# Layer-1 visit scheduling in the fused two-layer GNN kernel: finer node units, up to two visits per step, and a new PSUM layout for visit results

A Trainium2 kernel in raw Bass, reviewed for correctness before it was run.

## The reference

~~~python
import numpy as np
import jax
import jax.numpy as jnp
def _softmax(x, axis=-1):
    return jax.nn.softmax(x, axis=axis)
def _gelu(x):
    return jax.nn.gelu(x, approximate=True)
def _silu(x):
    return jax.nn.silu(x)
def _sigmoid(x):
    return jax.nn.sigmoid(x)
def _layernorm(x, axis=-1, eps=1e-05):
    m = jnp.mean(x, axis=axis, keepdims=True)
    v = jnp.var(x, axis=axis, keepdims=True)
    return (x - m) / jnp.sqrt(v + eps)
def _scatter_add(tgt, idx, src, axis=0):
    return tgt.at[idx].add(src)
def _segment_sum(src, seg, n):
    return jax.ops.segment_sum(src, seg, n)
kernel_name = 'mk_gnn_resnorm_d2_gnn_r8_77a32c'
def setup_inputs(seed: int=0):
    np.random.seed(seed)
    _w = jnp.asarray
    def _rec_inputs():
        import jax
        import jax.numpy as jnp
        _gk = jax.random.key(seed)
        x = -0.000202 + 1 * jax.random.normal(jax.random.fold_in(_gk, 1), (6250, 128), jnp.float32)
        src = jax.random.randint(jax.random.fold_in(_gk, 2), (200000,), 0, 6250, jnp.int32)
        dst = jax.random.randint(jax.random.fold_in(_gk, 3), (200000,), 0, 6250, jnp.int32)
        _o = jnp.argsort(dst, stable=True)
        src = src[_o]
        dst = dst[_o]
        edge_attr_128 = -4.21973e-05 + 0.999841 * jax.random.normal(jax.random.fold_in(_gk, 11), (200000, 128), jnp.float32)
        return (x, src, dst, edge_attr_128)
    x, src, dst, edge_attr_128 = _rec_inputs()
    def _L0_gnn_setup():
        import jax, jax.numpy as jnp
        import numpy as np
        HIDDEN = 128
        N_NODES = 6250
        N_EDGES = 75000
        EPS = 1e-05
        def _linear_params(key, fan_in, fan_out):
            kw, kb = jax.random.split(key)
            bound = 1.0 / np.sqrt(fan_in)
            W = jax.random.uniform(kw, (fan_in, fan_out), jnp.float32, -bound, bound)
            b = jax.random.uniform(kb, (fan_out,), jnp.float32, -bound, bound)
            return (W, b)
        def _mlp2(x, W1, b1, W2, b2):
            h = jax.nn.silu(x @ W1 + b1)
            return h @ W2 + b2
        def _layernorm(x, gamma, beta):
            mu = jnp.mean(x, axis=-1, keepdims=True)
            var = jnp.mean(jnp.square(x - mu), axis=-1, keepdims=True)
            return (x - mu) * jax.lax.rsqrt(var + EPS) * gamma + beta
        key = jax.random.key(seed)
        ks = jax.random.split(key, 8)
        h_node = jax.random.normal(ks[0], (N_NODES, HIDDEN), jnp.float32)
        h_edge = jax.random.normal(ks[1], (N_EDGES, HIDDEN), jnp.float32)
        edge_index = jax.random.randint(ks[2], (2, N_EDGES), 0, N_NODES, jnp.int64 if jax.config.jax_enable_x64 else jnp.int32)
        msg_W1, msg_b1 = _linear_params(ks[3], 3 * HIDDEN, HIDDEN)
        msg_W2, msg_b2 = _linear_params(ks[4], HIDDEN, HIDDEN)
        upd_W1, upd_b1 = _linear_params(ks[5], 2 * HIDDEN, HIDDEN)
        upd_W2, upd_b2 = _linear_params(ks[6], HIDDEN, HIDDEN)
        ln_gamma = jnp.ones((HIDDEN,), jnp.float32)
        ln_beta = jnp.zeros((HIDDEN,), jnp.float32)
        return {'h_node': h_node, 'h_edge': h_edge, 'edge_index': edge_index, 'msg_W1': msg_W1, 'msg_b1': msg_b1, 'msg_W2': msg_W2, 'msg_b2': msg_b2, 'upd_W1': upd_W1, 'upd_b1': upd_b1, 'upd_W2': upd_W2, 'upd_b2': upd_b2, 'ln_gamma': ln_gamma, 'ln_beta': ln_beta}
    _L0_gnn_all = _L0_gnn_setup()
    _L0_gnn_in = {k: v for k, v in _L0_gnn_all.items() if k in ('msg_W1', 'msg_b1', 'msg_W2', 'msg_b2', 'upd_W1', 'upd_b1', 'upd_W2', 'upd_b2', 'ln_gamma', 'ln_beta')}
    del _L0_gnn_all
    def _L1_gnn_setup():
        import jax, jax.numpy as jnp
        import numpy as np
        N_NODES = 6250
        N_EDGES = 100000
        D = 128
        key = jax.random.key(seed)
        k1, k2, k3, k4 = jax.random.split(key, 4)
        node_feat = jax.random.normal(k1, (N_NODES, D), dtype=jnp.float32)
        edge_index = jax.random.randint(k2, (2, N_EDGES), 0, N_NODES, dtype=jnp.int32)
        W1 = jax.random.normal(k3, (2 * D, D), dtype=jnp.float32) * (1.0 / np.sqrt(2 * D))
        b1 = jnp.zeros((D,), dtype=jnp.float32)
        W2 = jax.random.normal(k4, (D, D), dtype=jnp.float32) * (1.0 / np.sqrt(D))
        b2 = jnp.zeros((D,), dtype=jnp.float32)
        return {'node_feat': node_feat, 'edge_index': edge_index, 'W1': W1, 'b1': b1, 'W2': W2, 'b2': b2}
    _L1_gnn_all = _L1_gnn_setup()
    _L1_gnn_in = {k: v for k, v in _L1_gnn_all.items() if k in ('W1', 'b1', 'W2', 'b2')}
    del _L1_gnn_all
    return {'x': x, 'src': src, 'dst': dst, 'edge_attr_128': edge_attr_128, 'L0_gnn_msg_W1': _L0_gnn_in['msg_W1'], 'L0_gnn_msg_b1': _L0_gnn_in['msg_b1'], 'L0_gnn_msg_W2': _L0_gnn_in['msg_W2'], 'L0_gnn_msg_b2': _L0_gnn_in['msg_b2'], 'L0_gnn_upd_W1': _L0_gnn_in['upd_W1'], 'L0_gnn_upd_b1': _L0_gnn_in['upd_b1'], 'L0_gnn_upd_W2': _L0_gnn_in['upd_W2'], 'L0_gnn_upd_b2': _L0_gnn_in['upd_b2'], 'L0_gnn_ln_gamma': _L0_gnn_in['ln_gamma'], 'L0_gnn_ln_beta': _L0_gnn_in['ln_beta'], 'L1_gnn_W1': _L1_gnn_in['W1'], 'L1_gnn_b1': _L1_gnn_in['b1'], 'L1_gnn_W2': _L1_gnn_in['W2'], 'L1_gnn_b2': _L1_gnn_in['b2']}
def reference(x, src, dst, edge_attr_128, L0_gnn_msg_W1, L0_gnn_msg_b1, L0_gnn_msg_W2, L0_gnn_msg_b2, L0_gnn_upd_W1, L0_gnn_upd_b1, L0_gnn_upd_W2, L0_gnn_upd_b2, L0_gnn_ln_gamma, L0_gnn_ln_beta, L1_gnn_W1, L1_gnn_b1, L1_gnn_W2, L1_gnn_b2):
    import jax
    import jax.numpy as jnp
    def _L0_gnn_ref(h_node, h_edge, edge_index, msg_W1, msg_b1, msg_W2, msg_b2, upd_W1, upd_b1, upd_W2, upd_b2, ln_gamma, ln_beta):
        import jax, jax.numpy as jnp
        import numpy as np
        HIDDEN = 128
        N_NODES = 6250
        N_EDGES = 75000
        EPS = 1e-05
        def _linear_params(key, fan_in, fan_out):
            kw, kb = jax.random.split(key)
            bound = 1.0 / np.sqrt(fan_in)
            W = jax.random.uniform(kw, (fan_in, fan_out), jnp.float32, -bound, bound)
            b = jax.random.uniform(kb, (fan_out,), jnp.float32, -bound, bound)
            return (W, b)
        def _mlp2(x, W1, b1, W2, b2):
            h = jax.nn.silu(x @ W1 + b1)
            return h @ W2 + b2
        def _layernorm(x, gamma, beta):
            mu = jnp.mean(x, axis=-1, keepdims=True)
            var = jnp.mean(jnp.square(x - mu), axis=-1, keepdims=True)
            return (x - mu) * jax.lax.rsqrt(var + EPS) * gamma + beta
        src, dst = (edge_index[0], edge_index[1])
        m_in = jnp.concatenate([h_node[src], h_node[dst], h_edge], axis=-1)
        m = _mlp2(m_in, msg_W1, msg_b1, msg_W2, msg_b2)
        agg = jax.ops.segment_sum(m, dst, num_segments=h_node.shape[0])
        h_new = _mlp2(jnp.concatenate([h_node, agg], axis=-1), upd_W1, upd_b1, upd_W2, upd_b2)
        return _layernorm(h_node + h_new, ln_gamma, ln_beta)
    def _L1_gnn_ref(node_feat, edge_index, W1, b1, W2, b2):
        import jax, jax.numpy as jnp
        import numpy as np
        N_NODES = 6250
        N_EDGES = 100000
        D = 128
        src, dst = (edge_index[0], edge_index[1])
        n = node_feat.shape[0]
        msgs = node_feat[src]
        agg = jax.ops.segment_sum(msgs, dst, num_segments=n)
        deg = jax.ops.segment_sum(jnp.ones_like(dst, dtype=node_feat.dtype), dst, num_segments=n)
        agg = agg / jnp.maximum(deg, 1.0)[:, None]
        h = jnp.concatenate([node_feat, agg], axis=-1)
        h = jax.nn.relu(h @ W1 + b1)
        h = jax.nn.relu(h @ W2 + b2)
        return h
    edge_index = jnp.stack([src, dst])
    x = _layernorm(x + _L0_gnn_ref(x, edge_attr_128, edge_index, L0_gnn_msg_W1, L0_gnn_msg_b1, L0_gnn_msg_W2, L0_gnn_msg_b2, L0_gnn_upd_W1, L0_gnn_upd_b1, L0_gnn_upd_W2, L0_gnn_upd_b2, L0_gnn_ln_gamma, L0_gnn_ln_beta), axis=-1)
    x = _layernorm(x + _L1_gnn_ref(x, edge_index, L1_gnn_W1, L1_gnn_b1, L1_gnn_W2, L1_gnn_b2), axis=-1)
    return x
_drawn_inputs = setup_inputs
def setup_inputs(seed=0):
    import zlib
    import numpy as np
    out = dict(_drawn_inputs(seed))
    spreads = {'L0_gnn_ln_gamma': (1.0, 0.2),
     'L0_gnn_ln_beta': (0.0, 0.1),
     'L1_gnn_b1': (0.0, 0.1),
     'L1_gnn_b2': (0.0, 0.1)}
    factors = {'L0_gnn_upd_b1': 8.0}
    for name, (base, spread) in spreads.items():
        noise = np.random.default_rng([zlib.crc32(name.encode()), seed]).standard_normal(out[name].shape)
        drawn = base * np.exp(spread * noise) if base else spread * noise
        out[name] = jnp.asarray(drawn.astype(out[name].dtype))
    for name, factor in factors.items():
        out[name] = (out[name] * factor).astype(out[name].dtype)
    return out
~~~

## The kernel before

This version passed the check below.

Parts that the change does not touch are left out, as marked.

~~~python
import numpy as np
import concourse.bass as bass
from concourse import mybir
from contextlib import ExitStack
F32, BF16, F16, I32 = mybir.dt.float32, mybir.dt.bfloat16, mybir.dt.float16, mybir.dt.int32
ALU = mybir.AluOpType
ACT = mybir.ActivationFunctionType
AX = mybir.AxisListType
N_NODES, N_EDGES, D = 6250, 200000, 128
P = 128
QT, GQ = 4, 7
GT = QT * GQ
GE = GT * P
GROUPS = -(-N_EDGES // GE)
TILES = GROUPS * GT
QUADS = GROUPS * GQ
EP = TILES * P
NB = -(-N_NODES // P)
NP_ = NB * P
NW = NP_ + P
SPREAD = -(-(EP - N_EDGES) // (NP_ - N_NODES))
W0 = 20
WIN = [(0, 10), (2, 10), (5, 12), (8, 12)]
AB = 25
A2 = 2 * AB
ROFF = [A2 * sum(w for _, w in WIN[:j]) for j in range(QT)]
RCOLS = ROFF[-1] + A2 * WIN[-1][1]
GW = 120
WN = 40
LR, LC = 3, 44
KR = 5
NLO = [max(0, 16 * q - 10) for q in range(GQ)]
KQ = 3 * WN
CQ, RE = 2, 3
CE = CQ * QT * P
UB, LAST_B = 4, 46
SLACK = 40
U_LEN = 9
VB, RA, RT, LEAD, AHEAD = 14, 4, 12, 4, 10
NQ = -(-(-(-N_EDGES // P)) // QT)
FULL = -(-N_EDGES // P)
LASTQ = P - W0
CLEARED = 96
CH = 7
CHUNKS = NB // CH
PARTS = [(0, 13), (13, 25), (25, 37), (37, NB)]
CN = CH * P
HN = CN // 2
SW = D + 1
SWP = 132
EPS = 1e-5
SKIP = 8192
def plan_units():
    units, lo = [], 0
    while lo < LAST_B:
        hi = min(lo + UB, LAST_B)
        units.append((lo, hi, -(-(P * hi + SLACK) // 112) * GQ + 1))
        lo = hi
    return units + [(LAST_B, NB, QUADS)]
def plan_visits(units):
    done, visits, s = [0] * GROUPS, [], 0
    while sum(done) < GROUPS * NB:
        ready = max([hi for lo, hi, s0 in units if s0 + U_LEN <= s], default=0)
        best = None
        for d in range(GROUPS):
            if s < (d + 1) * GQ + GQ + 2 or ready < NB and 112 * d + SLACK + GW > P * ready:
                continue
            n = min(ready - done[d], VB)
            if n > 0 and (n >= 8 or s >= QUADS - 2 * GQ) and (best is None or n > best[0] and ready < NB):
                best = (n, d)
        if best:
            n, d = best
            visits.append((s, d, done[d], done[d] + n))
            done[d] += n
        s += 1
    return visits
UNITS = plan_units()
VISITS = plan_visits(UNITS)
LAST_UNITS = [(lo, min(lo + UB, NB)) for lo in range(0, NB, UB)]
def plan_last():
    at = []
    for lo, hi in LAST_UNITS:
        s = max(s for s, d, b0, b1 in VISITS if 112 * d - SLACK < P * hi) + 2
        at.append(max(s, at[-1] + 1 if at else 0))
    return at
LAST_AT = plan_last()
L_LEN = 8
ENDQ = LAST_AT[-1] + L_LEN + 1
UNIT_AT = {s0 + k: (u, k) for u, (lo, hi, s0) in enumerate(UNITS) for k in range(-4, U_LEN + 1)}
VISIT_AT = {s: i for i, (s, d, lo, hi) in enumerate(VISITS)}
LAST_VISIT = [max(i for i, (s, d, b0, b1) in enumerate(VISITS) if 112 * d - SLACK < P * hi) for lo, hi in LAST_UNITS]
def plan_slots():
    slots, used, before, rounds, late = [], {}, [], [], 0
    for i, (s, d, lo, hi) in enumerate(VISITS):
        r = i % RA
        if s >= QUADS + LEAD:
            r, late = late % RT, late + 1
        slots.append(r)
        before.append(used[r][-1] if r in used else None)
        used.setdefault(r, []).append(i)
        rounds.append(len(used[r]))
    return slots, before, rounds
SLOT, BEFORE, ROUND = plan_slots()
def plan_loads():
    at, last = {}, 0
    for i, (s, d, lo, hi) in enumerate(VISITS):
        last = max(last, s - (AHEAD if s >= QUADS + AHEAD + LEAD else LEAD))
        at.setdefault(last, []).append(i)
    return at
LOADS_AT = plan_loads()
def changes_of_sums():
    n, at = 0, {}
    for s in range(ENDQ):
        if s % GQ == 0 and 0 < s <= QUADS:
            n += 1
            at["sums", s // GQ - 1] = n
        if s - 1 in VISIT_AT:
            n += 1
            at["visit", VISIT_AT[s - 1]] = n
        if UNIT_AT.get(s, (0, 0))[1] == 1:
            n += 1
            at["zero", UNIT_AT[s][0]] = n
    return at
CHANGE = changes_of_sums()
def bass_gnn_two_layers(nc, x_nm, xT, eT, src_pt, dst_pt, src_row, dst_row, dst_first, dst_last,
                        mW1, mb1, mW2, mb2, uW1, ub1, uW2, ub2, gamma, beta, W1, b1, W2, b2, out,
                        force_general=False):
    def dram(name, shape, dt):
        return nc.dram_tensor(name, shape, dt).ap()
    P_d = dram("P_d", (NP_, D), F32)
    Q_d = dram("Q_d", (NW, 3 * D), BF16)
    rel_d = dram("rel_d", (EP,), BF16)
    A_d = dram("A_d", (GROUPS, P, NB * P), BF16)
    acc_d = dram("acc_d", (NW, SWP), F32)
    x1_d = dram("x1_d", (NP_, D), F32)
    x1T_d = dram("x1T_d", (P, NP_), F32)
    deg_d = dram("deg_d", (NP_,), F32)
    rdeg_d = dram("rdeg_d", (NP_,), F32)
    with ExitStack() as top:
        def sem(name, ctx=top):
            return ctx.enter_context(nc.semaphore(name))
        def sb(name, shape, dt=F32, ctx=top):
            return ctx.enter_context(nc.sbuf_tensor(name, shape, dt))
        sumT = sb("sumT", [P, NW])
        deg = sb("deg", [P, NW])
        flag = sb("flag", [1, 1], I32)
        offs = sb("offs", [1, QUADS], I32)
        gbase = sb("gbase", [1, GROUPS], I32)
        ident = sb("ident", [P, P])
# ... lines 150 to 155 left out
        iotaN = sb("iotaN", [P, GQ, KR, WN // KR + 2], F16)
        iotaK = [sb(f"iotaK{j}", [P, KR, A2 * w // KR + 2], F16) for j, (w0, w) in enumerate(WIN)]
        wc = sb("wc", [P, D])
        eps_col = sb("eps_col", [P, 1])
# ... lines 160 to 181 left out
def run_parts(nc, builders, prefixes, sem, v):
    parts = []
    for build, prefix in zip(builders, prefixes):
        with ExitStack() as ctx:
            parts.append(build(nc, ctx, sem, lambda n, s, d=F32: ctx.enter_context(nc.sbuf_tensor(prefix + n, s, d)), v))
# ... lines 187 to 209 left out
def build_prepare(nc, ctx, sem, sb, v):
# ... lines 211 to 217 left out
    PR, QR = 4, 4
# ... lines 219 to 221 left out
    RP, RC = 2 * GROUPS, GE // 2
# ... lines 223 to 236 left out
    ps_p, ps_q = ([ctx.enter_context(nc.psum_tensor(f"ps_{n}{i}", [P, 8, D], F32)) for i in range(2)] for n in "pq")
# ... lines 238 to 247 left out
    def sync(sp):
# ... lines 249 to 254 left out
        for k in range(2):
            sp.dma_start(R_i[k * GROUPS:(k + 1) * GROUPS, :],
                         bass.AP(rows.tensor, rows.offset + k * RC, [[GE, GROUPS], [1, RC + 1]])).then_inc(r_in, 16)
        for to, a in ((mw2, v["mW2"]), (v["u1a"], v["uW1"][0:D, :]), (u1b, v["uW1"][D:2 * D, :]), (v["u2"], v["uW2"])):
            sp.dma_start(to[:], a).then_inc(u_in, 16)
# ... lines 260 to 283 left out
    def gpsimd(pool):
        pool.iota(pid_i[:], [[0, 1]], base=0, channel_multiplier=1).then_inc(made, 1)
        pool.iota(iota[:], [[1, P]], base=0, channel_multiplier=0, allow_small_or_imprecise_dtypes=True).then_inc(made, 1)
        pool.memset(ident[:], 0.0).then_inc(made, 1)
        pool.memset(identb[:], 0.0).then_inc(made, 1)
# ... lines 289 to 291 left out
        pool.memset(v["ones_row"][:], 1.0)
        pool.iota(first_i[:], [[0, 1]], base=0, channel_multiplier=GE * N_NODES // N_EDGES).then_inc(made, 1)
        pool.memset(v["eps_col"][:], EPS)
        pool.memset(ones_col[:], 1.0)
# ... lines 296 to 299 left out
        for t, (w0, w) in zip(iotaK, WIN):
            n = A2 * w // KR
            pool.iota(t[:, :, 0:n], [[n, KR], [1, n]], base=w0, **wide).then_inc(made, 1)
        pool.wait_ge(made, 10)
        for m in (ident, identb):
# ... lines 305 to 307 left out
        for c in range(GT):
            q, t = divmod(c, QT)
            pool.indirect_dma_start(v["gath"][:, q, t * D:(t + 1) * D], None, v["x_nm"],
                                    bass.IndirectOffsetOnAxis(ap=v["src_i"][0][:, c:c + 1], axis=0)).then_inc(v["g_in"][q], 16)
    def tensor(pe):
        pe.wait_ge(w_in, 16)
        def table(c, half):
# ... lines 315 to 318 left out
            for j in range(CH):
                nodes = xT_sb[:, c * CN:(c + 1) * CN].rearrange("k (p j) -> k j p", j=CH)[:, j, :]
                last = nc.tensor.matmul(ps[c % 2][:, j, :], nodes, wab[:, half, :], start=True, stop=True)
            last.then_inc(done, 1)
        for c in range(CHUNKS):
            table(c, 1)
# ... lines 325 to 340 left out
    def scalar(act):
        act.dma_start(v["src_i"][0][:], v["src_pt"][:, 0:GT]).then_inc(s_in, 16)
        firsts, lasts = v["dst_first"], v["dst_last"]
        with nc.allow_non_contiguous_dma(reason="one word for each group"):
            for k in range(2):
                act.dma_start(RB_i[k * GROUPS:(k + 1) * GROUPS, :],
                              firsts[0:TILES].rearrange("(g t) -> g t", t=GT)[:, 0:1]).then_inc(r_in, 16)
        act.dma_start(F_i[:], bass.AP(firsts.tensor, firsts.offset, [[GT, GROUPS], [1, GT + 1]])).then_inc(t_in, 16)
        act.dma_start(L_i[:], lasts.rearrange("(g t) -> g t", t=GT)).then_inc(t_in, 16)
        act.dma_start(F1_i[:], firsts[0:TILES].rearrange("(a t) -> a t", a=1)).then_inc(t_in, 16)
# ... lines 351 to 380 left out
    def vector(dve):
# ... lines 382 to 386 left out
        V = nc.vector
# ... lines 388 to 390 left out
        def checks():
# ... lines 392 to 396 left out
            F = F_i[:, 0:GT]
# ... lines 398 to 461 left out
        dve.wait_ge(bad_sum, 1)
        V.tensor_scalar(flag[:], ps_q[0][0:1, 0, 0:1], 1.0, None, ALU.min).then_inc(flag_ready, 1)
    def settled(eng):
        eng.wait_ge(made, 12)
# ... lines 466 to 481 left out
def build_edges(nc, ctx, sem, sb, v):
# ... lines 483 to 489 left out
    ps_pre = [ctx.enter_context(nc.psum_tensor(f"ps_pre{k}", [P, QT * D], F32)) for k in range(2)]
    ps_cnt = ctx.enter_context(nc.psum_tensor("ps_cnt", [P, 2, 512], F32))
    ps_sum = ctx.enter_context(nc.psum_tensor("ps_sum", [P, 512], F32))
    ps_l1 = [ctx.enter_context(nc.psum_tensor(f"ps_l1{k}", [P, 512], F32)) for k in range(2)]
    ps_u = ctx.enter_context(nc.psum_tensor("ps_u", [P, 512], F32))
# ... lines 495 to 501 left out
    with ExitStack() as shared:
        gen = general_path(nc, shared, lambda n: next(either), lambda n, s, d=F32: shared.enter_context(nc.sbuf_tensor(n, s, d)),
# ... lines 504 to 510 left out
    st_u = sb("st_u", [P, UB, 6])
    mv_u = [sb(f"mv_u{k}", [P, UB, 2]) for k in range(2)]
    sd_u = [sb(f"sd_u{k}", [P, UB]) for k in range(2)]
    rs_u = [sb(f"rs_u{k}", [P, UB]) for k in range(2)]
    shift_u = sb("shift_u", [P, UB])
    dg = sb("dg", [P, UB])
    st_l, mv_l = sb("st_l", [P, UB, 6]), [sb(f"mv_l{k}", [P, UB, 2]) for k in range(2)]
    sd_l, rs_l, shift_l = ([sb(f"{n}_l{k}", [P, UB]) for k in range(2)] for n in ("sd", "rs", "shift"))
    A_v = [sb(f"A_v{r}", [P, VB * P], BF16) for r in range(RA)]
    dst_i = [v["dst_i0"], sb("dst_i1", [P, GT], I32)]
    first_i = [v["first_i0"], sb("first_i1", [P, GT], I32)]
# ... lines 522 to 536 left out
    carry = [sb(f"carry{k}", [P, A2], BF16) for k in range(2)]
    A_v += [edgeK[k][:, 0:VB * P] for k in range(2)]
    A_v += [counts[k][:].rearrange("p a d -> p (a d)")[:, j * VB * P:(j + 1) * VB * P] for k in range(2) for j in range(3)]
    xT_l, x_l = [gath[:, i, :] for i in range(3)], [gath[:, 3 + i, :] for i in range(3)]
    hT_l, z_l = pre, [t[:, 0:UB * D] for t in eT_c]
    ps_h, ps_y = ps_pre, [ps_cnt[:, k, :] for k in range(2)]
    w1, w2, b1_sb, b2bc = v["w1"], v["w2"], v["b1_sb"], v["b2bc"]
    zrow, onesb = v["zrow"], v["onesb"]
    e_in, i_in, r_in = v["e_in"], v["i_in"], v["r_in"]
    s_in = [sem(f"s_in{k}") for k in range(2)]
    q_in = [sem(f"q_in{k}") for k in range(2)]
    c_out = [sem(f"c_out{k}") for k in range(2)]
    prepared = sem("prepared")
    turn_mm, turned = sem("turn_mm"), sem("turned")
    nodes = sem("nodes")
    onehots = sem("onehots")
    keyed, far, near = sem("keyed"), sem("far"), sem("near")
    pre_mm, cnt_mm, sum_mm = sem("pre_mm"), sem("cnt_mm"), sem("sum_mm")
    pre_add, silu, cnt_copy = sem("pre_add"), sem("silu"), sem("cnt_copy")
    carried = sem("carried")
    changed = sem("sums_changed")
    dv = sem("key_parts")
    a_in = [sem(f"av_in{r}") for r in range(RT)]
    l_xT_in, l_x_in, l_out = ([sem(f"l_{n}{i}") for i in range(3)] for n in ("xT_in", "x_in", "out"))
    l_mean, l_hidden, l_relu, l_y, l_z, l_var, l_sd, l_rs, l_norm, l_dv = (
        sem(f"l_{n}") for n in ("mean", "hidden", "relu", "y", "z", "var", "sd", "rs", "norm", "parts"))
    dg_io, dg_ready = sem("dg_io"), sem("dg_ready")
    def unit_at(s, k):
        u, j = UNIT_AT.get(s, (None, None))
        return u if j == k else None
    def columns(u):
        lo, hi, s0 = UNITS[u]
        return slice(lo * P, hi * P), hi - lo
    def last_at(s, k):
        return LAST_AT.index(s - k) if s - k in LAST_AT else None
    def last_columns(w):
        lo, hi = LAST_UNITS[w]
        return slice(lo * P, hi * P), hi - lo
    def sync(sp):
        v["settled"](sp)
        def load_q(g):
            base = sp.value_load(gbase[0:1, g:g + 1], min_val=0, max_val=NP_ - 1)
            first = v["Q_d"][bass.ds(base, WN), :]
            rest = v["Q_d"][bass.ds(base + NLO[1], WN), :]
            sp.dma_start(Qw[g % 2][:, 0, :], bass.AP(first.tensor, first.offset, [[D, KQ], [1, D]])).then_inc(q_in[g % 2], 16)
            sp.dma_start(Qw[g % 2][:, 1:GQ, :], bass.AP(rest.tensor, rest.offset, [[D, KQ], [3 * D * (NLO[2] - NLO[1]), GQ - 1],
                                                                                [1, D]])).then_inc(q_in[g % 2], 16)
        def load_ids(g):
# ... lines 585 to 589 left out
        def load_chunk_of(s):
            c = s // CQ + RE
            if s % CQ == CQ - 1 and c < QUADS // CQ and s < NQ:
                sp.wait_ge(nodes, s + 1)
                sp.dma_start(rel_c[c % RE][:], v["rel_d"][c * CE:(c + 1) * CE].partition_broadcast(KQ)).then_inc(r_in[c % RE], 16)
                sp.wait_ge(pre_mm, s + 1)
                sp.dma_start(eT_c[c % RE][:], v["eT"][:, c * CE:(c + 1) * CE]).then_inc(e_in[c % RE], 16)
        def store(g, part):
            lo, hi = PARTS[part]
            sp.wait_ge(cnt_copy, min(g * GQ + GQ, NQ))
            sp.dma_start(v["A_d"][g][:, lo * P:hi * P],
                         counts[g % 2][:, lo:hi, :].rearrange("p a d -> p (a d)")).then_inc(c_out[g % 2], 16)
        def load_visit(i):
            s, d, lo, hi = VISITS[i]
            r = SLOT[i]
            if BEFORE[i] is not None:
                sp.wait_ge(l1_mm, BEFORE[i] + 1)
            if r >= RA:
                sp.wait_ge(cnt_mm, NQ)
            if r >= RA + 2:
                sp.wait_ge(c_out[(r - RA - 2) // 3], 16 * len(PARTS) * (GROUPS // 2))
            sp.wait_ge(c_out[d % 2], 16 * len(PARTS) * (d // 2 + 1))
            sp.dma_start(A_v[r][:, 0:(hi - lo) * P], v["A_d"][d][:, lo * P:hi * P]).then_inc(a_in[r], 16)
        def unit_loads(s):
            u = unit_at(s, -4)
# ... lines 615 to 629 left out
        def unit_degrees(s):
            u = unit_at(s, 2)
            if u is not None:
                cols, n = columns(u)
                sp.wait_ge(changed, CHANGE["sums", UNITS[u][2] // GQ - 1])
                sp.dma_start(v["deg_d"][cols].rearrange("(a n) -> a n", a=1), deg[0:1, cols]).then_inc(dg_io, 16)
            u = unit_at(s, 4)
# ... lines 637 to 681 left out
    def gpsimd(pool):
        v["settled"](pool)
        v["table_stored"](pool)
        def fast():
            for g in range(1, GROUPS):
                pool.wait_ge(s_in[g % 2], 16 * ((g + 1) // 2))
                for q in range(GQ):
                    pool.wait_ge(pre_add, (g - 1) * GQ + q + 1)
                    for t in range(QT):
# ... lines 691 to 693 left out
                        pool.indirect_dma_start(
                            gath[:, q, t * D:(t + 1) * D], None, v["P_d"],
                            bass.IndirectOffsetOnAxis(ap=src_i[g % 2][:, c:c + 1], axis=0)).then_inc(g_in[q], 16)
            for w in range(len(LAST_UNITS)):
                cols, n = last_columns(w)
                pool.wait_ge(changed, CHANGE["visit", LAST_VISIT[w]])
                pool.wait_ge(dg_io, 64 * (1 + next(u for u, (b0, b1, s0) in enumerate(UNITS) if LAST_UNITS[w][1] <= b1)))
                nc.gpsimd.tensor_tensor(sumT[:, cols], sumT[:, cols], deg[:, cols], ALU.mult).then_inc(l_mean, 1)
        fork(pool, flag, fast, gen["gpsimd"], force_general)
    def vector(dve):
        v["settled"](dve)
        V = nc.vector
        def make_keys(g):
# ... lines 707 to 720 left out
            kq, bq, rq = (t[:].rearrange("p (q t) -> p q t", t=QT) for t in (key[k], blk_i, rel_q))
            for j, (w0, w) in enumerate(WIN):
                last = V.scalar_tensor_tensor(kq[:, :, j], bq[:, :, j], float(w), rq[:, :, j], ALU.mult, ALU.add)
            last.then_inc(keyed, 1)
        def clear(g):
            if g >= 2:
                dve.wait_ge(c_out[g % 2], 16 * len(PARTS) * (g // 2))
            V.memset(counts[g % 2][:, :, CLEARED if (g + 1) * GQ <= NQ else 0:P], 0.0).then_inc(prepared, 1)
        def expand(s):
            c, o = s // CQ, (s % CQ) * QT * P
# ... lines 731 to 735 left out
        def hots(s):
# ... lines 737 to 739 left out
            for j in range(QT):
                V.tensor_scalar(edgeL[x][:, j, :], iotaL[:, :, 0:LC], low[k][:, q * QT + j:q * QT + j + 1], None, ALU.is_equal)
            for j, (w0, w) in enumerate(WIN):
                last = V.tensor_scalar(edgeK[x][:, ROFF[j]:ROFF[j] + A2 * w], iotaK[j][:, :, 0:A2 * w // KR],
                                       key[k][:, q * QT + j:q * QT + j + 1], None, ALU.is_equal)
            last.then_inc(onehots, 1)
        def add(s):
# ... lines 747 to 749 left out
                dve.wait_ge(silu, s - 1)
            if s < GQ:
                V.tensor_copy(pre[s % 2][:], ps_pre[s % 2][:]).then_inc(pre_add, 1)
                return
            dve.wait_ge(g_in[q], 16 * (QT * g + min(QT, FULL - s * QT)))
            V.tensor_tensor(pre[s % 2][:], ps_pre[s % 2][:], gath[:, q, :], ALU.add).then_inc(pre_add, 1)
        def add_sums(g):
            base = dve.value_load(gbase[0:1, g:g + 1], min_val=0, max_val=NP_ - 1)
            dve.wait_ge(sum_mm, min((g + 1) * GQ, NQ))
            if g >= 1:
                dve.wait_ge(changed, CHANGE["sums", g] - 1)
            V.tensor_tensor(sumT[:, bass.ds(base, P)], ps_sum[:, 0:P], sumT[:, bass.ds(base, P)], ALU.add)
            V.tensor_tensor(deg[0:1, bass.ds(base, P)], ps_sum[0:1, P:2 * P], deg[0:1, bass.ds(base, P)],
                            ALU.add).then_inc(changed, 1)
        def add_visit(i):
            base = dve.value_load(gbase[0:1, VISITS[i][1]:VISITS[i][1] + 1], min_val=0, max_val=NP_ - 1)
            dve.wait_ge(l1_mm, i + 1)
            dve.wait_ge(changed, CHANGE["visit", i] - 1)
            V.tensor_tensor(sumT[:, bass.ds(base, GW)], ps_l1[i % 2][:, 0:GW], sumT[:, bass.ds(base, GW)],
                            ALU.add).then_inc(changed, 1)
        parts = [0]
        def link(ins):
            parts[0] += 1
            ins.then_inc(u_dv, 1)
            dve.wait_ge(u_dv, parts[0])
        def unit_step(s):
            u = unit_at(s, 1)
            if u is not None:
                cols, n = columns(u)
                dve.wait_ge(u_hidden, u + 1)
                dve.wait_ge(changed, CHANGE["zero", u] - 1)
                V.memset(sumT[:, cols], 0.0).then_inc(changed, 1)
            u = unit_at(s, 2)
            if u is not None:
                cols, n = columns(u)
                dve.wait_ge(u_out, u + 1)
                for j in range(n):
# ... lines 787 to 822 left out
            if u is not None:
                lo, hi, s0 = UNITS[u]
                dve.wait_ge(u_hi, u + 1)
                V.tensor_tensor(x1h[:, lo:hi, 1, :], x_u[:, 0:hi - lo, :], x1h[:, lo:hi, 0, :], ALU.subtract).then_inc(u_lo, 1)
            u = unit_at(s, 6)
            if u is not None:
# ... lines 829 to 837 left out
        def last_step(s):
            w = last_at(s, 3)
            if w is not None:
# ... lines 841 to 848 left out
                dve.wait_ge(l_x_in[w % 3], 16 * (w // 3 + 1))
                V.scalar_tensor_tensor(z, z, 0.0, x_l[w % 3].rearrange("p (j n) -> p j n", n=D)[:, 0:n, :], ALU.max,
                                       ALU.add).then_inc(l_z, 1)
                dve.wait_ge(l_z, 2 * w + 2)
# ... lines 853 to 867 left out
        def fast():
            make_keys(0)
            clear(0)
            expand(0)
            expand(1)
            dve.wait_ge(prepared, 1)
            hots(0)
            for s in range(ENDQ):
                g, q = divmod(s, GQ)
                if s < NQ:
                    add(s)
                if q == 0 and 0 < g <= GROUPS:
                    add_sums(g - 1)
                if s + 2 < NQ:
                    expand(s + 2)
                if s + 1 < NQ:
                    if q == GQ - 1:
                        dve.wait_ge(prepared, g + 2)
                    hots(s + 1)
                if s - 1 in VISIT_AT:
                    add_visit(VISIT_AT[s - 1])
                unit_step(s)
                if g + 1 < GROUPS and q == 2:
                    make_keys(g + 1)
                if g + 1 < GROUPS and q == 5:
                    clear(g + 1)
                last_step(s)
        fork(dve, flag, fast, gen["vector"], force_general)
    def tensor(pe):
        v["settled"](pe)
        v["banks_read"](pe)
        T = nc.tensor
        def turn(s):
            pe.wait_ge(g_in[s], 16 * QT)
            if s >= 2:
                pe.wait_ge(turned, s - 1)
            for t in range(QT):
                last = T.matmul(ps_l1[s % 2][:, t * P:(t + 1) * P], gath[:, s, t * D:(t + 1) * D], ident[:], is_transpose=True,
                                start=True, stop=True)
            last.then_inc(turn_mm, 1)
# ... lines 908 to 927 left out
        def count(s):
# ... lines 929 to 933 left out
            for b in range(2):
                o = ps_cnt[:, b, 0:AB * W0].rearrange("p (a d) -> p a d", d=W0)
                for j, (w0, w) in enumerate(WIN):
                    r = edgeK[x][:, ROFF[j] + b * AB * w:ROFF[j] + (b + 1) * AB * w].rearrange("p (a d) -> p a d", d=w)
                    last = T.matmul(o[:, :, w0:w0 + w], edgeL[x][:, j, 0:P], r, start=(j == 0),
                                    stop=(j == QT - 1 and q == 0), skip_group_check=True)
            if q > 0:
                pe.wait_ge(carried, g * (GQ - 1) + q)
# ... lines 942 to 946 left out
        def sums(s):
            g, q = divmod(s, GQ)
            x = s % 2
            pe.wait_ge(silu, s + 1)
            if q == 0:
                if g > 0:
                    pe.wait_ge(changed, CHANGE["sums", g - 1])
                T.matmul(ps_sum[:, 0:2 * P], zrow[:, 0:P], zrow[:], start=True, stop=True)
            cols = slice(NLO[q], NLO[q] + WN)
            for t in range(QT):
                T.matmul(ps_sum[:, cols], h[x][:, t, :], edgeN[x][:, t, :], start=False, stop=True, skip_group_check=True)
            for t in range(QT):
                last = T.matmul(ps_sum[:, P + NLO[q]:P + NLO[q] + WN], onesb[:], edgeB[x][:, t, :], start=False, stop=True,
                                skip_group_check=True)
            last.then_inc(sum_mm, 1)
        def visit(i):
            s, d, lo, hi = VISITS[i]
            A = A_v[SLOT[i]]
            pe.wait_ge(a_in[SLOT[i]], 16 * ROUND[i])
            pe.wait_ge(u_lo, 1 + next(u for u, (b0, b1, s0) in enumerate(UNITS) if hi <= b1))
            if i >= 2:
                pe.wait_ge(changed, CHANGE["visit", i - 2])
            for a in range(lo, hi):
                for part in range(2):
                    last = T.matmul(ps_l1[i % 2][:, 0:GW], x1h[:, a, part, :], A[:, (a - lo) * P:(a - lo) * P + GW],
                                    start=(a == lo and part == 0), stop=(a == hi - 1 and part == 1))
            last.then_inc(l1_mm, 1)
        def unit_step(s):
            u = unit_at(s, 0)
            if u is not None:
                cols, n = columns(u)
                o = ps_u[:, 0:n * P]
                pe.wait_ge(changed, CHANGE["sums", s // GQ - 1])
                pe.wait_ge(u_xT_in, 16 * (u + 1))
                if u > 0:
                    pe.wait_ge(u_xT, u)
                T.matmul(o, wagg[:], sumT[:, cols], start=True, stop=False)
                T.matmul(o, bagg[:], deg[0:1, cols], start=False, stop=False)
                T.matmul(o, u1a[:], xT_u[:, 0:n * P], start=False, stop=True).then_inc(u_hidden, 1)
            u = unit_at(s, 1)
            if u is not None:
                cols, n = columns(u)
                pe.wait_ge(u_silu, u + 1)
# ... lines 990 to 1012 left out
        def last_step(s):
            w = last_at(s, 0)
            if w is not None:
# ... lines 1016 to 1026 left out
                pe.wait_ge(l_mean, w + 1)
                T.matmul(o, w1[:, 1, :], sumT[:, cols], start=False, stop=True).then_inc(l_hidden, 1)
            w = last_at(s, 2)
            if w is not None:
                n, k = last_columns(w)[1], w % 2
                pe.wait_ge(l_relu, w + 1)
                if w >= 2:
                    pe.wait_ge(l_z, 2 * (w - 2) + 1)
                for j in range(n):
                    last = T.matmul(ps_y[k][:, j * D:(j + 1) * D], hT_l[k][:, j * P:(j + 1) * P], w2[:], start=True, stop=True)
                last.then_inc(l_y, 1)
        def fast():
            turn(0)
            turn(1)
            products(0)
            count(0)
            for s in range(ENDQ):
                if s + 1 < NQ:
                    products(s + 1)
                if s + 2 < GQ:
                    turn(s + 2)
                unit_step(s)
                if s in VISIT_AT:
                    visit(VISIT_AT[s])
                last_step(s)
                if s < NQ:
                    sums(s)
                if s + 1 < NQ:
                    count(s + 1)
        fork(pe, flag, fast, gen["tensor"], force_general)
    def scalar(act):
        v["settled"](act)
        A = nc.scalar
        def copy_counts(s, off, off_next):
            g, q = divmod(s, GQ)
            k, x = g % 2, s % 2
            if q == 0:
                act.wait_ge(prepared, g + 1)
            act.wait_ge(cnt_mm, s + 1)
            A.activation(counts[k][:].rearrange("p (b a) d -> p b a d", b=2)[:, :, :, bass.ds(off, W0)],
                         ps_cnt[:, :, 0:AB * W0].rearrange("p b (a d) -> p b a d", d=W0),
                         ACT.Copy).then_inc(cnt_copy, 1)
            if q < GQ - 1 and s + 1 < NQ:
                act.wait_ge(cnt_copy, s + 1)
                A.activation(carry[1 - x][:].unsqueeze(2), counts[k][:, :, bass.ds(off_next, 1)],
                             ACT.Copy).then_inc(carried, 1)
        def turn(s):
            act.wait_ge(turn_mm, s + 1)
            A.activation(gath[:, s, :], ps_l1[s % 2][:], ACT.Copy).then_inc(turned, 1)
        def distances(s):
            k, q = (s // GQ) % 2, s % GQ
# ... lines 1078 to 1101 left out
        def unit_step(s):
# ... lines 1103 to 1116 left out
            if u is not None:
# ... lines 1118 to 1126 left out
                act.wait_ge(u_x1, u + 1)
                A.activation(x1h[:, lo:hi, 0, :], x_u[:, 0:hi - lo, :], ACT.Copy).then_inc(u_hi, 1)
            u = unit_at(s, 8)
            if u is not None:
# ... lines 1131 to 1213 left out
def general_path(nc, ctx, sem, sb, v, layer, e_buf, ps_a, ps_b):
    ident, wc, acc_d = v["ident"], v["wc"], v["acc_d"]
    L = f"{layer}"
# ... lines 1217 to 1235 left out
    DVE_STEPS = 7
    def sync(sp):
# ... lines 1238 to 1243 left out
        with sp.Fori(0, TILES) as t:
            sp.wait_ge(done, t + 1)
            if layer == 0:
                sp.dma_start(e_buf[:, 0:P], v["eT"][:, bass.ds(t * P, P)]).then_inc(ld["e"], 16)
            with nc.allow_non_contiguous_dma(reason="one index for each partition"):
                sp.dma_start(src_c[:], v["src_row"][bass.ds(t * P, P)].rearrange("(p a) -> p a", a=1)).then_inc(ld["src"], 16)
                sp.dma_start(dst_c[:], v["dst_row"][bass.ds(t * P, P)].rearrange("(p a) -> p a", a=1)).then_inc(ld["dst"], 16)
            sp.dma_start(dst_r[:], v["dst_row"][bass.ds(t * P, P)].partition_broadcast(P)).then_inc(ld["dsts"], 16)
        sp.wait_ge(done, TILES + 1)
        with sp.Fori(0, NB) as b:
            sp.wait_ge(bc, b + 1)
            sp.dma_start(back[:], acc_d[bass.ds(b * P, P), :]).then_inc(bk, 16)
    def gpsimd(pool):
        pool.memset(new[:], 0.0)
# ... lines 1258 to 1266 left out
        with pool.Fori(0, TILES) as t:
# ... lines 1268 to 1270 left out
            if layer == 0:
                pool.indirect_dma_start(rows[:], None, table, at(src_c[:, 0:1])).then_inc(ga["rows"], 16)
                pool.indirect_dma_start(q_rows[:], None, v["Q_d"], at(dst_c[:, 0:1])).then_inc(ga["q"], 16)
            else:
                pool.indirect_dma_start(hm[:, 0:D], None, table, at(src_c[:, 0:1])).then_inc(ga["rows"], 16)
            pool.indirect_dma_start(old[:], None, acc_d, at(dst_c[:, 0:1])).then_inc(ga["old"], 16)
            pool.wait_ge(vm, DVE_STEPS * (t + 1))
            pool.sem_inc(turn, 1)
# ... lines 1279 to 1282 left out
    def vector(dve):
        V = nc.vector
        dve.wait_ge(mk, 2)
        with dve.Fori(0, TILES) as t:
# ... lines 1287 to 1292 left out
            dve.wait_ge(ld["dsts"], 16 * (t + 1))
            dve.wait_ge(done, t + 1)
            link(V.tensor_copy(dst_f[:], dst_c[:]))
            link(V.tensor_scalar(same[:], dst_r[:], dst_f[:, 0:1], None, ALU.is_equal))
# ... lines 1297 to 1301 left out
            if layer == 0:
# ... lines 1303 to 1306 left out
                for part in range(3):
                    dve.wait_ge(sm, 4 * t + part + 1)
                    V.tensor_tensor(tmp[:], tmp[:], q_rows[:, part * D:(part + 1) * D], ALU.add).then_inc(sm, 1)
                dve.wait_ge(pm, 2 * t + 2)
            else:
# ... lines 1312 to 1325 left out
    def tensor(pe):
        T = nc.tensor
# ... lines 1328 to 1342 left out
def build_nodes(nc, ctx, sem, sb, v):
# ... lines 1344 to 1347 left out
    for build, prefix in ((update_0, "u0_"), (sums_1, ""), (update_1, "")):
        with ExitStack() as part:
            parts.append(build(nc, part, sem, lambda n, s, d=F32: part.enter_context(nc.sbuf_tensor(prefix + n, s, d)), v))
# ... lines 1351 to 1394 left out
def update_0(nc, ctx, sem, sb, v):
# ... lines 1396 to 1398 left out
    R, RB = 3, 4
# ... lines 1400 to 1411 left out
    ps_h, ps_y, ps_t = ([ctx.enter_context(nc.psum_tensor(f"u0_{n}{i}", [P, 2, 512], F32)) for i in range(m)]
# ... lines 1413 to 1421 left out
    def sync(sp):
        for c in range(CHUNKS):
# ... lines 1424 to 1430 left out
            if c == 2:
                sp.dma_start(v["deg_d"].rearrange("(a n) -> a n", a=1), deg[0:1, 0:NP_]).then_inc(dg_io, 16)
                sp.wait_ge(dg_io, 16)
                sp.dma_start(dg[:], v["deg_d"].rearrange("(p j) -> p j", j=NB)).then_inc(dg_io, 16)
                load_weights(nc, sp, v)
        sp.wait_ge(dg_ready, 1)
        sp.dma_start(v["rdeg_d"].rearrange("(p j) -> p j", j=NB), dg[:]).then_inc(dg_io, 16)
        sp.wait_ge(dg_io, 48)
    def transpose(pe, c):
        T = nc.tensor
# ... lines 1441 to 1447 left out
    def tensor(pe):
        T = nc.tensor
# ... lines 1450 to 1478 left out
    def scalar(act):
        A = nc.scalar
# ... lines 1481 to 1503 left out
    def gpsimd(pool):
        G = nc.gpsimd
# ... lines 1506 to 1518 left out
    def vector(dve):
        V = nc.vector
# ... lines 1521 to 1559 left out
def sums_1(nc, ctx, sem, sb, v):
    ps = [ctx.enter_context(nc.psum_tensor(f"ps_n{i}", [P, 512], F32)) for i in range(2)]
    gen = general_path(nc, ctx, sem, sb, v, 1, None, ps[0], ps[1])
    def settled(eng):
        for done in (v["x_norm"], v["t_cp"]):
            eng.wait_ge(done, CHUNKS)
        eng.wait_ge(v["dg_io"], 48)
    def sync(sp):
# ... lines 1568 to 1582 left out
    def gpsimd(pool):
        settled(pool)
        gen["gpsimd"](pool)
        pool.wait_ge(gen["bc"], NB + 1)
    return dict(sync=sync, tensor=tensor, scalar=scalar, gpsimd=gpsimd, vector=vector)
def update_1(nc, ctx, sem, sb, v):
# ... lines 1589 to 1596 left out
    ps_h, ps_y = ([ctx.enter_context(nc.psum_tensor(f"u1_{n}{i}", [P, 2, 512], F32)) for i in range(2)] for n in "hy")
# ... lines 1598 to 1605 left out
    def gpsimd(pool):
        pool.wait_ge(v["rdeg_in"], 16)
        for c in range(CHUNKS):
            cols = slice(c * CN, (c + 1) * CN)
            nc.gpsimd.tensor_tensor(sumT[:, cols], sumT[:, cols], rdeg[:, cols], ALU.mult).then_inc(scaled, 1)
    def tensor(pe):
        T = nc.tensor
# ... lines 1613 to 1657 left out
    def vector(dve):
        V = nc.vector
# ... lines 1660 to 1682 left out
def kernel(x, src, dst, edge_attr_128, L0_gnn_msg_W1, L0_gnn_msg_b1, L0_gnn_msg_W2, L0_gnn_msg_b2, L0_gnn_upd_W1,
# ... lines 1684 to 1709 left out
    aps = {k: nc.dram_tensor(k, a.shape, mybir.dt.from_np(a.dtype), kind="ExternalInput").ap() for k, a in arrays.items()}
    out = nc.dram_tensor("out", (NP_, D), F32, kind="ExternalOutput").ap()
# ... lines 1712 to 1715 left out
~~~

## The change

The change starts layer-1 aggregation earlier and fills more of the tensor engine's time while the layer-0 edge loop is still running. From block 28 to block 46, node units shrink to two blocks, and a step before `QUADS` may hold two visits that share the budget `VB`. Each of the two `ps_l1` tensors is cut into four 128-column parts, so eight visit results can be outstanding before the tensor engine must wait for the vector engine. The load plan also delays each load to the step of the visit that last used its slot.

~~~diff
--- before.py
+++ after.py
@@ -32,9 +32,9 @@
 NLO = [max(0, 16 * q - 10) for q in range(GQ)]
 KQ = 3 * WN
 CQ, RE = 2, 3
 CE = CQ * QT * P
-UB, LAST_B = 4, 46
+UB, FINE_B, LAST_B = 4, 28, 46
 SLACK = 40
 U_LEN = 9
 VB, RA, RT, LEAD, AHEAD = 14, 4, 12, 4, 10
 NQ = -(-(-(-N_EDGES // P)) // QT)
@@ -52,27 +52,30 @@
 SKIP = 8192
 def plan_units():
     units, lo = [], 0
     while lo < LAST_B:
-        hi = min(lo + UB, LAST_B)
+        hi = min(lo + (2 if lo >= FINE_B else UB), LAST_B)
         units.append((lo, hi, -(-(P * hi + SLACK) // 112) * GQ + 1))
         lo = hi
     return units + [(LAST_B, NB, QUADS)]
 def plan_visits(units):
     done, visits, s = [0] * GROUPS, [], 0
     while sum(done) < GROUPS * NB:
         ready = max([hi for lo, hi, s0 in units if s0 + U_LEN <= s], default=0)
-        best = None
-        for d in range(GROUPS):
-            if s < (d + 1) * GQ + GQ + 2 or ready < NB and 112 * d + SLACK + GW > P * ready:
-                continue
-            n = min(ready - done[d], VB)
-            if n > 0 and (n >= 8 or s >= QUADS - 2 * GQ) and (best is None or n > best[0] and ready < NB):
-                best = (n, d)
-        if best:
-            n, d = best
-            visits.append((s, d, done[d], done[d] + n))
-            done[d] += n
+        left = VB
+        for _ in range(2 if s < QUADS else 1):
+            best = None
+            for d in range(GROUPS):
+                if s < (d + 1) * GQ + GQ + 2 or ready < NB and 112 * d + SLACK + GW > P * ready:
+                    continue
+                n = min(ready - done[d], left)
+                if n >= (4 if s < QUADS - 2 * GQ else 1) and (best is None or n > best[0] and ready < NB):
+                    best = (n, d)
+            if best:
+                n, d = best
+                visits.append((s, d, done[d], done[d] + n))
+                done[d] += n
+                left -= n
         s += 1
     return visits
 UNITS = plan_units()
 VISITS = plan_visits(UNITS)
@@ -86,9 +89,9 @@
 LAST_AT = plan_last()
 L_LEN = 8
 ENDQ = LAST_AT[-1] + L_LEN + 1
 UNIT_AT = {s0 + k: (u, k) for u, (lo, hi, s0) in enumerate(UNITS) for k in range(-4, U_LEN + 1)}
-VISIT_AT = {s: i for i, (s, d, lo, hi) in enumerate(VISITS)}
+VISITS_AT = {s: [i for i, v in enumerate(VISITS) if v[0] == s] for s, d, lo, hi in VISITS}
 LAST_VISIT = [max(i for i, (s, d, b0, b1) in enumerate(VISITS) if 112 * d - SLACK < P * hi) for lo, hi in LAST_UNITS]
 def plan_slots():
     slots, used, before, rounds, late = [], {}, [], [], 0
     for i, (s, d, lo, hi) in enumerate(VISITS):
@@ -103,9 +106,10 @@
 SLOT, BEFORE, ROUND = plan_slots()
 def plan_loads():
     at, last = {}, 0
     for i, (s, d, lo, hi) in enumerate(VISITS):
-        last = max(last, s - (AHEAD if s >= QUADS + AHEAD + LEAD else LEAD))
+        last = max(last, s - (AHEAD if s >= QUADS + AHEAD + LEAD else LEAD),
+                   -1 if BEFORE[i] is None else VISITS[BEFORE[i]][0])
         at.setdefault(last, []).append(i)
     return at
 LOADS_AT = plan_loads()
 def changes_of_sums():
@@ -113,11 +117,11 @@
     for s in range(ENDQ):
         if s % GQ == 0 and 0 < s <= QUADS:
             n += 1
             at["sums", s // GQ - 1] = n
-        if s - 1 in VISIT_AT:
+        for i in VISITS_AT.get(s - 1, ()):
             n += 1
-            at["visit", VISIT_AT[s - 1]] = n
+            at["visit", i] = n
         if UNIT_AT.get(s, (0, 0))[1] == 1:
             n += 1
             at["zero", UNIT_AT[s][0]] = n
     return at
@@ -560,8 +564,10 @@
     l_xT_in, l_x_in, l_out = ([sem(f"l_{n}{i}") for i in range(3)] for n in ("xT_in", "x_in", "out"))
     l_mean, l_hidden, l_relu, l_y, l_z, l_var, l_sd, l_rs, l_norm, l_dv = (
         sem(f"l_{n}") for n in ("mean", "hidden", "relu", "y", "z", "var", "sd", "rs", "norm", "parts"))
     dg_io, dg_ready = sem("dg_io"), sem("dg_ready")
+    def l1_part(i):
+        return ps_l1[i % 2][:, i // 2 % 4 * P:i // 2 % 4 * P + GW]
     def unit_at(s, k):
         u, j = UNIT_AT.get(s, (None, None))
         return u if j == k else None
     def columns(u):
@@ -764,9 +770,9 @@
         def add_visit(i):
             base = dve.value_load(gbase[0:1, VISITS[i][1]:VISITS[i][1] + 1], min_val=0, max_val=NP_ - 1)
             dve.wait_ge(l1_mm, i + 1)
             dve.wait_ge(changed, CHANGE["visit", i] - 1)
-            V.tensor_tensor(sumT[:, bass.ds(base, GW)], ps_l1[i % 2][:, 0:GW], sumT[:, bass.ds(base, GW)],
+            V.tensor_tensor(sumT[:, bass.ds(base, GW)], l1_part(i), sumT[:, bass.ds(base, GW)],
                             ALU.add).then_inc(changed, 1)
         parts = [0]
         def link(ins):
             parts[0] += 1
@@ -883,10 +889,10 @@
                 if s + 1 < NQ:
                     if q == GQ - 1:
                         dve.wait_ge(prepared, g + 2)
                     hots(s + 1)
-                if s - 1 in VISIT_AT:
-                    add_visit(VISIT_AT[s - 1])
+                for i in VISITS_AT.get(s - 1, ()):
+                    add_visit(i)
                 unit_step(s)
                 if g + 1 < GROUPS and q == 2:
                     make_keys(g + 1)
                 if g + 1 < GROUPS and q == 5:
@@ -963,13 +969,13 @@
             s, d, lo, hi = VISITS[i]
             A = A_v[SLOT[i]]
             pe.wait_ge(a_in[SLOT[i]], 16 * ROUND[i])
             pe.wait_ge(u_lo, 1 + next(u for u, (b0, b1, s0) in enumerate(UNITS) if hi <= b1))
-            if i >= 2:
-                pe.wait_ge(changed, CHANGE["visit", i - 2])
+            if i >= 8:
+                pe.wait_ge(changed, CHANGE["visit", i - 8])
             for a in range(lo, hi):
                 for part in range(2):
-                    last = T.matmul(ps_l1[i % 2][:, 0:GW], x1h[:, a, part, :], A[:, (a - lo) * P:(a - lo) * P + GW],
+                    last = T.matmul(l1_part(i), x1h[:, a, part, :], A[:, (a - lo) * P:(a - lo) * P + GW],
                                     start=(a == lo and part == 0), stop=(a == hi - 1 and part == 1))
             last.then_inc(l1_mm, 1)
         def unit_step(s):
             u = unit_at(s, 0)
@@ -1045,10 +1051,10 @@
                     products(s + 1)
                 if s + 2 < GQ:
                     turn(s + 2)
                 unit_step(s)
-                if s in VISIT_AT:
-                    visit(VISIT_AT[s])
+                for i in VISITS_AT.get(s, ()):
+                    visit(i)
                 last_step(s)
                 if s < NQ:
                     sums(s)
                 if s + 1 < NQ:
~~~

## The check

The check is the build for the chip, then a run in the instruction-level simulator with its race detector on. The run must end, and the outputs must be finite and agree with the reference within bounds. The ways it can end:

A. it passes
B. a data race: two accesses to the same memory (SBUF, PSUM or DRAM) that nothing orders, a PSUM bank conflict among them
C. a semaphore race: a wait that different increments can meet, or an increment or clear that is not ordered with a wait and can change what the wait sees
D. deadlock or hang: instructions wait on each other for ever, whether the build finds the cycle, the simulator stops, or the run times out
E. NaN or inf turns up in an output or on the way
F. wrong values: finite, but they differ from the reference by more than the check allows
G. a read of memory that was never written or still holds another tile's data, or an access out of bounds
H. the build refuses the kernel: no space, an operand or instruction that the hardware rules do not allow, or a check of the builder such as low-precision accumulation
I. the chip stops the program with an error

## The review, before the run

**Unit plan.** `UNIT_AT` covers `s0-4 .. s0+9`, which is 14 steps, so two units closer than 14 steps would overwrite each other's entries. The new `s0` values are 36, 71, 106, 134, 169, 197, 232, 246, 260, 281, 295, 309, 330, 344, 358, 372, 392. The smallest gap is 14, which the old plan already had between 358 and 372. No entry is lost.

**Zeroing of `sumT`.** `s0` is still derived from `P * hi + SLACK`, so later layer-0 sums stay above the zeroed columns. The test `112 * d + SLACK + GW > P * ready` keeps visits inside zeroed columns. Safe.

**`changed` counts.** `changes_of_sums` counts sums, then every visit of step `s - 1`, then the zeroing. The vector loop runs in that order, and each add waits for `CHANGE[...] - 1`. `LAST_VISIT` takes the largest index, so the GpSimd scaling still follows every add to its columns. Safe.

**`A_v` slots.** A load waits on `l1_mm` for `BEFORE[i]`, and the visit waits for `16 * ROUND[i]`. Early slots repeat every four visits, and with at most two visits per step the previous user is at least two steps back. The new term in `plan_loads` stops SP from blocking on a step it has not yet reached. Stores of group `d` precede its loads: a unit with `s0 = 7k + 1` is ready at `7k + 10` and admits only `d <= k - 2`. No cycle found.

**Deadlock through PSUM reuse.** Visit `i` waits for the add of `i - 8`, which lies at least three steps back before `QUADS`. No cycle.

**Accumulation.** A visit's `start=True` clears written-bits over its whole bank. PE runs visits in order and each group stops before the next begins, so no open sum is lost. The old bytes stay readable, and `turn` already puts four `start=True` outputs in one bank. Values should be right.

**`ps_l1`, the place that deserves the least trust.** Each `ps_l1[k]` is `[P, 512]` in F32, exactly one 2 KiB bank. `l1_part(i)` selects bank `i % 2` and part `i // 2 % 4`. Visits 0, 2, 4 and 6 therefore share one bank, on all 128 partitions.

The old code waited for `CHANGE["visit", i - 2]`, so the vector engine had finished with the bank before PE wrote it again. The new wait is for `i - 8`. That protects the same columns but not the same bank.

With real numbers, `ready` becomes 4 at step 45, and groups 0 to 3 each offer `n = 4`. Visits 0 and 1 run at step 45, and visits 2 and 3 at step 46. `add_visit(0)` runs in vector step 46, after `add(46)`, `expand(48)` and `hots(47)`. It reads columns 0:120 of bank 0.

PE's visit 2 writes columns 128:248 of that bank in PE step 46. Before it come `count(46)`, `sums(45)` and `products(47)`. What they need from the vector engine (`hots(46)`, `add(45)`, the expansion for 47) was issued by vector step 45. Visit 2's own waits are `a_in`, `u_lo` and, only for `i >= 8`, `changed`. None implies that `add_visit(0)` is done.

A slot reload does not help either. It waits on `l1_mm`, which PE raises, not on the vector add. After `NQ` even the indirect ordering through `add` and `hots` disappears.

The Trainium skill's PSUM page says that two engines on one bank and quadrant collide even at disjoint columns, and that guarding must be by bank. This is an unordered PE write against a vector read in one bank. Several banks' worth of visits repeat the pattern, two per step, so real overlap is likely too. The change passes only if the detector compares bytes alone.

**Numerics and bounds.** `3 * 128 + 120 = 504 <= 512`, and `n <= VB`. All 120 columns read were written by the same visit. Safe.

Chances: A 0.24, B 0.64, C 0.02, D 0.04, E 0.01, F 0.02, G 0.01, H 0.01, I 0.01.

Forecast: B

## The result

The version failed with a data race.

~~~text
PsumBankConflict: PSUM bank conflict (core 0): PE WRITE(ps_l10) and the earlier DVE READ(ps_l10) both use PSUM bank 5, partitions 0-31, and nothing orders them: the earlier instruction is DVE instruction #682 and engine PE is only synchronized with DVE instructions through #671. Two engines may not access one 2048-byte PSUM bank within the same 32-partition quadrant at the same time, reads included and whether or not their bytes overlap (here partitions 0-127 on DVE and 0-127 on PE): the bank is one single-ported RAM per partition and the hardware does not arbitrate. On trn2 the NEFF runs to completion and NRT reports TRAINIUM_NC_ERROR_TYPE_PSUM_COLLISION (NRT_EXEC_COMPLETED_WITH_ERR, code 1004), a colliding read can return corrupted data and a colliding Activation or DVE write is mostly dropped; measured for every pairing of a PE write, an Activation read or write and a DVE read or write in one block, clean across quadrants and across banks. Order the two with a semaphore wait, or put them on different banks. (neuron-cc's scheduler fences such pairs, in a pass concourse does not run; Tile serializes the accesses to each PSUM bank.)
Prior Instruction I-42606 : DVE TensorTensor out=[dt.float32@sumT_set:R[DVE_tmp_42609][[6400, 128], [1, 120]]] in=[dt.float32@ps_l10_set:[[512, 128], [1, 120]], dt.float32@sumT_set:R[DVE_tmp_42609][[6400, 128], [1, 120]]] op=AluOpType.add  update:S[sums_changed]++1
Current Instruction I-6176 :  PE Matmult wait:S[un_lo]>=1 out=[dt.float32@ps_l10_set+128:[[512, 128], [1, 120]]] in=[dt.bfloat16@A_v2_set:[[1792, 128], [1, 120]], dt.float16@x1h_set:[[12544, 128], [1, 128]]] start_tensor_calc=True stop_tensor_calc=False tile_size=(128, 128) tile_position=(0, 0) 
~~~

## The repair

A later version passed the same check. Against the failing version:

~~~diff
--- before.py
+++ after.py
@@ -106,18 +106,27 @@
 SLOT, BEFORE, ROUND = plan_slots()
 def plan_loads():
     at, last = {}, 0
     for i, (s, d, lo, hi) in enumerate(VISITS):
         last = max(last, s - (AHEAD if s >= QUADS + AHEAD + LEAD else LEAD),
                    -1 if BEFORE[i] is None else VISITS[BEFORE[i]][0])
         at.setdefault(last, []).append(i)
     return at
 LOADS_AT = plan_loads()
+def plan_banks():
+    bank, freed, last = [], [], [None, None]
+    for k, s in enumerate(sorted(VISITS_AT)):
+        for j, i in enumerate(VISITS_AT[s]):
+            bank.append((k % 2, j))
+            freed.append(last[k % 2])
+        last[k % 2] = VISITS_AT[s][-1]
+    return bank, freed
+BANK, FREED = plan_banks()
 def changes_of_sums():
     n, at = 0, {}
     for s in range(ENDQ):
         if s % GQ == 0 and 0 < s <= QUADS:
             n += 1
             at["sums", s // GQ - 1] = n
         for i in VISITS_AT.get(s - 1, ()):
             n += 1
             at["visit", i] = n
@@ -560,19 +569,20 @@
     carried = sem("carried")
     changed = sem("sums_changed")
     dv = sem("key_parts")
     a_in = [sem(f"av_in{r}") for r in range(RT)]
     l_xT_in, l_x_in, l_out = ([sem(f"l_{n}{i}") for i in range(3)] for n in ("xT_in", "x_in", "out"))
     l_mean, l_hidden, l_relu, l_y, l_z, l_var, l_sd, l_rs, l_norm, l_dv = (
         sem(f"l_{n}") for n in ("mean", "hidden", "relu", "y", "z", "var", "sd", "rs", "norm", "parts"))
     dg_io, dg_ready = sem("dg_io"), sem("dg_ready")
     def l1_part(i):
-        return ps_l1[i % 2][:, i // 2 % 4 * P:i // 2 % 4 * P + GW]
+        k, j = BANK[i]
+        return ps_l1[k][:, j * P:j * P + GW]
     def unit_at(s, k):
         u, j = UNIT_AT.get(s, (None, None))
         return u if j == k else None
     def columns(u):
         lo, hi, s0 = UNITS[u]
         return slice(lo * P, hi * P), hi - lo
     def last_at(s, k):
         return LAST_AT.index(s - k) if s - k in LAST_AT else None
     def last_columns(w):
@@ -763,19 +773,19 @@
             base = dve.value_load(gbase[0:1, g:g + 1], min_val=0, max_val=NP_ - 1)
             dve.wait_ge(sum_mm, min((g + 1) * GQ, NQ))
             if g >= 1:
                 dve.wait_ge(changed, CHANGE["sums", g] - 1)
             V.tensor_tensor(sumT[:, bass.ds(base, P)], ps_sum[:, 0:P], sumT[:, bass.ds(base, P)], ALU.add)
             V.tensor_tensor(deg[0:1, bass.ds(base, P)], ps_sum[0:1, P:2 * P], deg[0:1, bass.ds(base, P)],
                             ALU.add).then_inc(changed, 1)
         def add_visit(i):
             base = dve.value_load(gbase[0:1, VISITS[i][1]:VISITS[i][1] + 1], min_val=0, max_val=NP_ - 1)
-            dve.wait_ge(l1_mm, i + 1)
+            dve.wait_ge(l1_mm, VISITS_AT[VISITS[i][0]][-1] + 1)
             dve.wait_ge(changed, CHANGE["visit", i] - 1)
             V.tensor_tensor(sumT[:, bass.ds(base, GW)], l1_part(i), sumT[:, bass.ds(base, GW)],
                             ALU.add).then_inc(changed, 1)
         parts = [0]
         def link(ins):
             parts[0] += 1
             ins.then_inc(u_dv, 1)
             dve.wait_ge(u_dv, parts[0])
         def unit_step(s):
@@ -964,20 +974,20 @@
             for t in range(QT):
                 last = T.matmul(ps_sum[:, P + NLO[q]:P + NLO[q] + WN], onesb[:], edgeB[x][:, t, :], start=False, stop=True,
                                 skip_group_check=True)
             last.then_inc(sum_mm, 1)
         def visit(i):
             s, d, lo, hi = VISITS[i]
             A = A_v[SLOT[i]]
             pe.wait_ge(a_in[SLOT[i]], 16 * ROUND[i])
             pe.wait_ge(u_lo, 1 + next(u for u, (b0, b1, s0) in enumerate(UNITS) if hi <= b1))
-            if i >= 8:
-                pe.wait_ge(changed, CHANGE["visit", i - 8])
+            if FREED[i] is not None:
+                pe.wait_ge(changed, CHANGE["visit", FREED[i]])
             for a in range(lo, hi):
                 for part in range(2):
                     last = T.matmul(l1_part(i), x1h[:, a, part, :], A[:, (a - lo) * P:(a - lo) * P + GW],
                                     start=(a == lo and part == 0), stop=(a == hi - 1 and part == 1))
             last.then_inc(l1_mm, 1)
         def unit_step(s):
             u = unit_at(s, 0)
             if u is not None:
                 cols, n = columns(u)
~~~

## Which parts matter

Each of these was run through the same check:

- only the part of the repair at lines 115 to 115 (from `def changes_of_sums():`) of the failing version: failed with a data race, as before
- only the part of the repair at lines 772 to 772 (from `dve.wait_ge(l1_mm, i + 1)`) of the failing version: failed with a data race, as before
- the repair without its part at lines 569 to 569 (from `return ps_l1[i % 2][:, i // 2 % 4 * P:i // 2 % 4 * P + GW]`) of the failing version: failed with a data race, as before
- the repair without its part at lines 772 to 772 (from `dve.wait_ge(l1_mm, i + 1)`) of the failing version: failed with a data race ("PsumBankConflict: PSUM bank conflict (core 0): DVE READ(ps_l10) and the earlier PE WRITE(ps_l10) both use PSUM bank 5, partitions 0-31, and nothing orders them: the earlier instruction is PE instruction #1385 and engine DVE is only synchronized with PE instructions through #1377. Two engines may not access one 2048-byte PSUM bank within the same 32-partition quadrant at the same time, reads included and whether or not their bytes overlap (here partitions 0-127 on PE and 0-127 on DVE): the bank is one single-ported RAM per partition and the hardware does ")
- the repair without its part at lines 973 to 974 (from `if i >= 8:`) of the failing version: failed with a data race, as before

## Why

The fault is a layout and a wait that no longer match. `l1_part(i)` returns `ps_l1[i % 2][:, i // 2 % 4 * P:i // 2 % 4 * P + GW]`. Each `ps_l1` tensor is `[P, 512]` in F32, which is one 2 KiB bank, so visits 0, 2, 4 and 6 lie side by side in one bank on all 128 partitions. The new wait, `if i >= 8:` with `CHANGE["visit", i - 8]`, protects the columns of one part. The version before waited for `i - 2`, which protected the bank.

The tool's message can be tied to visits.

- The first unit has `s0 = 36`, so four blocks are ready at step 45.
- Groups 0 to 3 then satisfy `112 * d + SLACK + GW <= P * ready` (496 against 512 for group 3). Each offers four blocks.
- With two visits per step, visits 0 and 1 fall at step 45, and visits 2 and 3 at step 46.
- Nothing more becomes ready until step 80, and every visit planned from then on ends above block 4. Only visits 0 to 3 can carry `un_lo>=1`.
- The PE instruction writes `ps_l10_set+128` and reads `A_v2_set`, which is visit 2. The earlier DVE read takes columns 0:120 of `ps_l10`, which is the add of visit 0.

In vector step 46 that add comes after `add(46)`, `expand(48)` and `hots(47)`. PE's visit 2 also sits in its step 46. The vector work PE needed up to there was issued by vector step 45. Visit 2 itself waits only for `a_in` and `u_lo`, since `i >= 8` is false. The detector therefore finds PE synchronized with DVE through #671, while the read is #682.

The repair has four parts.

- `plan_banks` gives all visits of one step the same bank and alternates banks from one visited step to the next. `FREED[i]` is the last visit of the previous step that used that bank. The tables do nothing alone; that run still failed.
- `l1_part` uses `BANK`. Without it the race stays. Under the old mapping visit 2 is still in bank 0, while its `FREED` entry is `None`, because the table believes it is the first user of bank 1.
- The PE wait on `FREED` stops PE from writing a bank before the vector engine has drained it. Without it the race stays; the run does not show which pair collided. Counting visits suggests the visits of step 82 against the adds for the visits of step 80, because the `i - 8` wait there reaches back only to visits 0 and 1.
- The vector wait becomes `dve.wait_ge(l1_mm, VISITS_AT[VISITS[i][0]][-1] + 1)`. Two visits of a step now share a bank, so reading the first part must wait until PE has written the second. Without it the check fails the other way round, with a DVE read against an earlier PE write. Alone it does not help.

Together these order both directions by semaphore, whole bank by whole bank. They cure the collision and do not merely hide it. The repair leaves alone the finer units, the two-visits-per-step planner, the `changed` numbering and the new term in `plan_loads`, so none of those needed changing.

A smaller repair would keep the `i % 2` layout and restore the wait on `CHANGE["visit", i - 2]`, so that PE and DVE alternate on each bank as before (not run). The evidence does not settle its speed.

## On a chip

Yes, when the two accesses overlap in time: the Trainium skill's page on PSUM reports that a TensorE write and a VectorE read in one bank and quadrant raise `PSUM_COLLISION`, even at disjoint columns. The run then ends with status 1004 and the colliding read, here a visit's sum on its way into `sumT`, can return wrong data. How often these two would meet on silicon is not shown.

## The review in hindsight

The review named the fault, the bank, and the very pair of visits in the message. The deciding step was to treat the new wait by bank rather than by column: "That protects the same columns but not the same bank." It then counted the plan out to steps 45 and 46. It also listed what PE needs from the vector engine before visit 2, which showed that no indirect order exists.

It closed the tempting escape as well, noting that a slot reload waits on `l1_mm`, which PE raises itself.

One phrase is loose: "Several banks' worth of visits repeat the pattern" can be read as naming more banks than there are; `ps_l1` has two. The 0.24 left for a pass rested on a detector that compares bytes alone, and nothing in the code or in the skill page it cited suggested such a detector.

## What to carry to other kernels

When a PSUM tensor that fills one bank is cut into column parts to hold more results, the wait before reuse must still cover the whole bank and not just the part. Check both directions between two engines that use the same quadrant of the bank: the writer must wait until every reader of the bank that does not itself wait for the write is done, and a reader must wait until every write into that bank that could otherwise run beside the read is done. Leaving out either wait failed here. If results are grouped by bank, the bank table and the wait table must change together, since mixing an old mapping with a new wait failed as well.
